# Semaphore waits of the pipelined conv block: the value-testing wait helper replaced by direct waits guarded by pair position

A Trainium2 kernel in raw Bass, reviewed for correctness before it was run.

## The reference

~~~python
import numpy as np
import jax
import jax.numpy as jnp
def _softmax(x, axis=-1):
    return jax.nn.softmax(x, axis=axis)
def _gelu(x):
    return jax.nn.gelu(x, approximate=True)
def _silu(x):
    return jax.nn.silu(x)
def _sigmoid(x):
    return jax.nn.sigmoid(x)
def _layernorm(x, axis=-1, eps=1e-5):
    m = jnp.mean(x, axis=axis, keepdims=True)
    v = jnp.var(x, axis=axis, keepdims=True)
    return (x - m) / jnp.sqrt(v + eps)
def _scatter_add(tgt, idx, src, axis=0):
    return tgt.at[idx].add(src)
def _segment_sum(src, seg, n):
    return jax.ops.segment_sum(src, seg, n)
kernel_name = 'mk_conv_seq_d1_conv_nchw128_a1e073'
def setup_inputs(seed: int = 0):
    np.random.seed(seed)
    _w = jnp.asarray
    def _rec_inputs():
        import jax
        import jax.numpy as jnp
        _gk = jax.random.key(seed)
        x = -0.000125 + 0.9999 * jax.random.normal(jax.random.fold_in(_gk, 1), (4, 128, 128, 512), jnp.float32)
        return x
    x = _rec_inputs()
    def _L0_conv_setup():
        import jax, jax.numpy as jnp
        import numpy as np
        EPS = 1e-06
        KH, KW = (3, 3)
        def _rmsnorm2d(x, g):
            ms = jnp.mean(jnp.square(x), axis=1, keepdims=True)
            return x * jax.lax.rsqrt(ms + EPS) * g[None, :, None, None]
        key = jax.random.key(seed)
        ks = jax.random.split(key, 5)
        B, C, F, T = (4, 128, 128, 512)
        H = 2 * C
        x = jax.random.normal(ks[0], (B, C, F, T), dtype=jnp.float32)
        g_norm = jnp.ones((C,), dtype=jnp.float32)
        w_in = jax.random.normal(ks[1], (2 * H, C), dtype=jnp.float32) * 0.05
        b_in = jnp.zeros((2 * H,), dtype=jnp.float32)
        w_dw = jax.random.normal(ks[2], (H, 1, KH, KW), dtype=jnp.float32) * 0.1
        b_dw = jnp.zeros((H,), dtype=jnp.float32)
        w_out = jax.random.normal(ks[3], (C, H), dtype=jnp.float32) * 0.05
        b_out = jnp.zeros((C,), dtype=jnp.float32)
        return {'x': x, 'g_norm': g_norm, 'w_in': w_in, 'b_in': b_in, 'w_dw': w_dw, 'b_dw': b_dw, 'w_out': w_out, 'b_out': b_out}
    _L0_conv_all = _L0_conv_setup()
    _L0_conv_in = {k: v for k, v in _L0_conv_all.items() if k in ('g_norm', 'w_in', 'b_in', 'w_dw', 'b_dw', 'w_out', 'b_out', )}
    del _L0_conv_all
    return {
        "x": x,
        "L0_conv_g_norm": _L0_conv_in["g_norm"],
        "L0_conv_w_in": _L0_conv_in["w_in"],
        "L0_conv_b_in": _L0_conv_in["b_in"],
        "L0_conv_w_dw": _L0_conv_in["w_dw"],
        "L0_conv_b_dw": _L0_conv_in["b_dw"],
        "L0_conv_w_out": _L0_conv_in["w_out"],
        "L0_conv_b_out": _L0_conv_in["b_out"],
    }
def reference(x, L0_conv_g_norm, L0_conv_w_in, L0_conv_b_in, L0_conv_w_dw, L0_conv_b_dw, L0_conv_w_out, L0_conv_b_out):
    import jax
    import jax.numpy as jnp
    def _L0_conv_ref(x, g_norm, w_in, b_in, w_dw, b_dw, w_out, b_out):
        import jax, jax.numpy as jnp
        import numpy as np
        EPS = 1e-06
        KH, KW = (3, 3)
        def _rmsnorm2d(x, g):
            ms = jnp.mean(jnp.square(x), axis=1, keepdims=True)
            return x * jax.lax.rsqrt(ms + EPS) * g[None, :, None, None]
        B, C, F, T = x.shape
        H = w_dw.shape[0]
        y = _rmsnorm2d(x, g_norm)
        ab = jnp.einsum('oc,bcft->boft', w_in, y) + b_in[None, :, None, None]
        a, b = (ab[:, :H], ab[:, H:])
        y = a * jax.nn.sigmoid(b)
        y = jax.lax.conv_general_dilated(y, w_dw, window_strides=(1, 1), padding=[((KH - 1) // 2, KH // 2), (KW - 1, 0)], dimension_numbers=('NCHW', 'OIHW', 'NCHW'), feature_group_count=H) + b_dw[None, :, None, None]
        y = jax.nn.silu(y)
        out = jnp.einsum('co,boft->bcft', w_out, y) + b_out[None, :, None, None]
        return x + out
    def _gn(v, G=32, eps=1e-5):
        B_, C_, H_, W_ = v.shape
        g = v.reshape(B_, G, C_ // G, H_, W_)
        m = jnp.mean(g, axis=(2, 3, 4), keepdims=True)
        s = jnp.var(g, axis=(2, 3, 4), keepdims=True)
        return ((g - m) / jnp.sqrt(s + eps)).reshape(v.shape)
    def _ln_c(v, eps=1e-6):
        m = jnp.mean(v, axis=1, keepdims=True)
        s = jnp.var(v, axis=1, keepdims=True)
        return (v - m) / jnp.sqrt(s + eps)
    def _ln_t(v, eps=1e-5):
        m = jnp.mean(v, axis=-1, keepdims=True)
        s = jnp.var(v, axis=-1, keepdims=True)
        return (v - m) / jnp.sqrt(s + eps)
    def _to_tokens(v):
        B_, C_, H_, W_ = v.shape
        return v.reshape(B_, C_, H_ * W_).transpose(0, 2, 1)
    def _from_tokens(t, like):
        B_, C_, H_, W_ = like.shape
        return t.transpose(0, 2, 1).reshape(B_, C_, H_, W_)
    x = _L0_conv_ref(x, L0_conv_g_norm, L0_conv_w_in, L0_conv_b_in, L0_conv_w_dw, L0_conv_b_dw, L0_conv_w_out, L0_conv_b_out)
    return x
_drawn_inputs = setup_inputs
def setup_inputs(seed=0):
    import zlib
    import numpy as np
    out = dict(_drawn_inputs(seed))
    spreads = {'L0_conv_g_norm': (1.0, 0.6),
     'L0_conv_b_in': (0.0, 0.8),
     'L0_conv_b_dw': (0.0, 0.1),
     'L0_conv_b_out': (0.0, 0.1)}
    factors = {}
    for name, (base, spread) in spreads.items():
        noise = np.random.default_rng([zlib.crc32(name.encode()), seed]).standard_normal(out[name].shape)
        drawn = base * np.exp(spread * noise) if base else spread * noise
        out[name] = jnp.asarray(drawn.astype(out[name].dtype))
    for name, factor in factors.items():
        out[name] = (out[name] * factor).astype(out[name].dtype)
    return out
~~~

## The kernel before

This version passed the check below.

~~~python
import concourse.bass as bass
from concourse import mybir
from contextlib import ExitStack
EPS = 1e-6
KH, KW = 3, 3
ROWS = 2
STEPS = 8
YRING = 4
MID_TAPS = [(1, kw) for kw in range(KW)]
SIDE_TAPS = [(2, kw) for kw in range(KW)] + [(0, kw) for kw in range(KW)]
class Step:
    def __init__(self, image, group, k, pairs, images):
        self.image, self.group, self.k, self.pairs, self.images = image, group, k, pairs, images
        self.static = isinstance(image, int) and isinstance(group, int)
    def pair(self, lag):
        return Pair(self, self.k - lag)
class Pair:
    def __init__(self, step, off):
        self.step, self.off = step, off
        self.slot = off % STEPS
        if step.static:
            at = step.image * step.pairs + step.group * STEPS + off
            self.exists = 0 <= at < step.images * step.pairs
        else:
            self.exists = True
    def count(self, per_pair, more):
        s = self.step
        return (s.image * s.pairs + s.group * STEPS) * per_pair + (self.off * per_pair + more)
    def laps(self, more):
        s = self.step
        return (s.image * (s.pairs // STEPS) + s.group) * 16 + (self.off // STEPS + more) * 16
    def first_of_image(self):
        return isinstance(self.step.group, int) and (self.step.group * STEPS + self.off) % self.step.pairs == 0
    def last_of_image(self):
        return isinstance(self.step.group, int) and (self.step.group * STEPS + self.off + 1) % self.step.pairs == 0
    def place(self):
        s = self.step
        at = s.group * STEPS + self.off
        if isinstance(s.group, int) and s.group * STEPS + self.off < 0:
            return s.image - 1, at + s.pairs
        if s.static and at >= s.pairs:
            return s.image + at // s.pairs, at % s.pairs
        return s.image, at
def wait(engine, sem, value):
    if not isinstance(value, int) or value > 0:
        engine.wait_ge(sem, value)
def run_steps(engine, images, pairs, body):
    groups = pairs // STEPS
    def group(image, g):
        for k in range(STEPS):
            body(Step(image, g, k, pairs, images))
    group(0, 0)
    with engine.Fori(1, groups) as g:
        group(0, g)
    with engine.Fori(1, images) as image:
        group(image, 0)
        with engine.Fori(1, groups) as g:
            group(image, g)
    group(images, 0)
def conv_block(nc, x, g_norm, w_in_t, b_in, w_dw, b_dw, w_out_t, b_out, out):
    fp32, f32r = mybir.dt.float32, mybir.dt.float32r
    ALU, ACT = mybir.AluOpType, mybir.ActivationFunctionType
    B, C, F, T = x.shape
    HB = w_dw.shape[1]
    PAIRS = F // ROWS
    BLK = T // 128
    TP = T + KW + 1
    PAD = KW - 1
    x_v = x.rearrange("b c f t -> b c (f t)")
    out_v = out.rearrange("b c f t -> b c (f t)")
    PT = ROWS * T
    ctx = ExitStack()
    with ctx:
        def sb(name, shape, dt=fp32):
            return ctx.enter_context(nc.sbuf_tensor(name, shape, dt))
        def ps(name, shape):
            return ctx.enter_context(nc.psum_tensor(name, shape, fp32))
        def sem(name):
            return ctx.enter_context(nc.semaphore(name))
        ident = sb("ident", [128, 128])
        ident_r = sb("ident_r", [128, 128], f32r)
        ones = sb("ones", [128, 2])
        neg_half = sb("neg_half", [128, ROWS * BLK])
        unit = sb("unit", [128, ROWS * BLK])
        g_sb = sb("g_sb", [128, 1])
        win = sb("win", [128, 2 * HB * 128])
        win_hi = sb("win_hi", [128, 2 * HB * 128], f32r)
        win_lo = sb("win_lo", [128, 2 * HB * 128], f32r)
        wout = sb("wout", [128, HB, 128])
        wout_hi = sb("wout_hi", [128, HB, 128], f32r)
        wout_lo = sb("wout_lo", [128, HB, 128], f32r)
        wdw = sb("wdw", [128, HB, KH * KW])
        diag = sb("diag", [128, 128])
        diag_hi = sb("diag_hi", [128, HB, len(MID_TAPS), 128], f32r)
        diag_lo = sb("diag_lo", [128, HB, len(MID_TAPS), 128], f32r)
        bin_sb = sb("bin_sb", [128, 2 * HB])
        bin_half = sb("bin_half", [128, 2 * HB])
        bdw_sb = sb("bdw_sb", [128, HB])
        bout_sb = sb("bout_sb", [128, 1])
        xr = sb("xr", [128, STEPS, PT])
        xsq = sb("xsq", [128, 2, PT])
        ms_sb = sb("ms_sb", [128, 2, ROWS * BLK])
        rinv = sb("rinv", [128, ROWS * BLK])
        rinv_hi = sb("rinv_hi", [128, 2, ROWS * BLK], f32r)
        rinv_lo = sb("rinv_lo", [128, 2, ROWS * BLK], f32r)
        xn = sb("xn", [128, 2, T])
        xn_hi = sb("xn_hi", [128, 2, T], f32r)
        xn_lo = sb("xn_lo", [128, 2, T], f32r)
        th = sb("th", [128, 2, HB, T])
        ah = sb("ah", [128, 2, HB, T])
        y = sb("y", [128, HB, YRING * ROWS, TP])
        y_hi = sb("y_hi", [128, HB, 2 * ROWS, TP], f32r)
        y_lo = sb("y_lo", [128, HB, 2 * ROWS, TP], f32r)
        z = sb("z", [128, HB, PT])
        z_hi = sb("z_hi", [128, HB, 2, PT], f32r)
        z_lo = sb("z_lo", [128, HB, 2, PT], f32r)
        o = sb("o", [128, 2, T])
        p_norm = ps("p_norm", [128, T])
        p_b = ps("p_b", [128, T])
        p_a = ps("p_a", [128, T])
        p_o = ps("p_o", [128, T])
        p_conv = [ps(f"p_conv{h}", [128, ROWS, T]) for h in range(HB)]
        weights_loaded = sem("weights_loaded")
        ident_zero, ident_ready = sem("ident_zero"), sem("ident_ready")
        setup = sem("setup")
        weights_ready = sem("weights_ready")
        x_loaded = [sem(f"x_loaded{i}") for i in range(STEPS)]
        stored = [sem(f"stored{i}") for i in range(STEPS)]
        sq_ready, ms_ready, ms_read = sem("sq_ready"), sem("ms_ready"), sem("ms_read")
        pow_ready, rhi_ready, rinv_ready = sem("pow_ready"), sem("rhi_ready"), sem("rinv_ready")
        bc_ready = sem("bc_ready")
        xn_ready, xn_hi_ready, xn_lo_ready = sem("xn_ready"), sem("xn_hi_ready"), sem("xn_lo_ready")
        b_ready, a_ready, th_ready, ah_ready = sem("b_ready"), sem("a_ready"), sem("th_ready"), sem("ah_ready")
        y_ready, y_hi_ready, y_lo_ready = sem("y_ready"), sem("y_hi_ready"), sem("y_lo_ready")
        conv_ready = sem("conv_ready")
        tap_done = sem("tap_done")
        z_ready, z_hi_ready, z_lo_ready = sem("z_ready"), sem("z_hi_ready"), sem("z_lo_ready")
        p_o_ready, o_ready, out_ready = sem("p_o_ready"), sem("o_ready"), sem("out_ready")
        NT = len(SIDE_TAPS)
        LOADS = 7
        block = ctx.enter_context(nc.Block())
        @block.sync
        def _(sp):
            for dst, src in ((win[:, :], w_in_t), (g_sb[:, :], g_norm), (bin_sb[:, :], b_in),
                             (wdw[:, :, :], w_dw), (bdw_sb[:, :], b_dw), (wout[:, :, :], w_out_t),
                             (bout_sb[:, :], b_out)):
                sp.dma_start(dst, src).then_inc(weights_loaded, 16)
            def body(s):
                q, p = s.pair(STEPS), s.pair(0)
                if q.exists:
                    image, at = q.place()
                    wait(sp, out_ready, q.count(2, 2))
                    sp.dma_start(out_v[bass.ds(image, 1), :, bass.ds(at * PT, PT)].rearrange("o c n -> c (o n)"),
                                 xr[:, q.slot, :]).then_inc(stored[q.slot], 16)
                if p.exists:
                    image, at = p.place()
                    wait(sp, stored[p.slot], p.laps(0))
                    sp.dma_start(xr[:, p.slot, :],
                                 x_v[bass.ds(image, 1), :, bass.ds(at * PT, PT)].rearrange("o c n -> c (o n)")
                                 ).then_inc(x_loaded[p.slot], 16)
            run_steps(sp, B, PAIRS, body)
            for i in range(STEPS):
                sp.wait_ge(stored[i], 16 * B * PAIRS // STEPS)
        @block.gpsimd
        def _(pool):
            nc.gpsimd.memset(ident[:, :], 0.0).then_inc(ident_zero, 1)
            pool.wait_ge(ident_zero, 1)
            nc.gpsimd.affine_select(out=ident[:, :], in_=ident[:, :], compare_op=ALU.not_equal, fill=1.0,
                                    base=0, pattern=[[-1, 128]], channel_multiplier=1).then_inc(ident_ready, 1)
            nc.gpsimd.memset(neg_half[:, :], -0.5).then_inc(ident_ready, 1)
            nc.gpsimd.memset(unit[:, :], 1.0).then_inc(ident_ready, 1)
            pool.wait_ge(ident_ready, 3)
            def rinv_parts(p):
                if not p.exists:
                    return
                wait(pool, ms_read, p.count(1, 1))
                wait(pool, bc_ready, p.count(2, -2))
                nc.gpsimd.tensor_tensor(rinv[:, :], ms_sb[:, p.slot % 2, :], neg_half[:, :], ALU.pow
                                        ).then_inc(pow_ready, 1)
                wait(pool, pow_ready, p.count(1, 1))
                nc.gpsimd.tensor_tensor(rinv_hi[:, p.slot % 2, :], rinv[:, :], unit[:, :], ALU.mult
                                        ).then_inc(rhi_ready, 1)
                wait(pool, rhi_ready, p.count(1, 1))
                nc.gpsimd.tensor_tensor(rinv_lo[:, p.slot % 2, :], rinv[:, :],
                                        rinv_hi[:, p.slot % 2, :].bitcast(fp32), ALU.subtract
                                        ).then_inc(rinv_ready, 1)
            def y_low(p, r):
                if not p.exists:
                    return
                wait(pool, y_hi_ready, p.count(2, r + 1))
                a, b = (p.slot % YRING) * ROWS + r, (p.slot % 2) * ROWS + r
                nc.gpsimd.tensor_tensor(y_lo[:, :, b, PAD:PAD + T], y[:, :, a, PAD:PAD + T],
                                        y_hi[:, :, b, PAD:PAD + T].bitcast(fp32), ALU.subtract
                                        ).then_inc(y_lo_ready, 1)
            def xn_low(p, r):
                if not p.exists:
                    return
                wait(pool, xn_hi_ready, p.count(2, r + 1))
                nc.gpsimd.tensor_tensor(xn_lo[:, r, :], xn[:, r, :], xn_hi[:, r, :].bitcast(fp32),
                                        ALU.subtract).then_inc(xn_lo_ready, 1)
            def z_low(p, h):
                if not p.exists:
                    return
                wait(pool, z_hi_ready, p.count(2, h + 1))
                nc.gpsimd.tensor_tensor(z_lo[:, h, p.slot % 2, :], z[:, h, :],
                                        z_hi[:, h, p.slot % 2, :].bitcast(fp32), ALU.subtract
                                        ).then_inc(z_lo_ready, 1)
            def add_x(p, r):
                if not p.exists:
                    return
                wait(pool, o_ready, p.count(2, r + 1))
                xs = xr[:, p.slot, r * T:(r + 1) * T]
                nc.gpsimd.tensor_tensor(xs, o[:, r, :], xs, ALU.add).then_inc(out_ready, 1)
            def body(s):
                y_low(s.pair(3), 1)
                add_x(s.pair(6), 0)
                z_low(s.pair(5), 1)
                rinv_parts(s.pair(0))
                xn_low(s.pair(1), 0)
                y_low(s.pair(2), 0)
                add_x(s.pair(6), 1)
                z_low(s.pair(4), 0)
                xn_low(s.pair(1), 1)
            run_steps(pool, B, PAIRS, body)
        @block.scalar
        def _(act):
            act.wait_ge(weights_ready, 1)
            def square(p):
                if not p.exists:
                    return
                wait(act, x_loaded[p.slot], p.laps(1))
                wait(act, ms_ready, p.count(1, -1))
                nc.scalar.activation(xsq[:, p.slot % 2, :], xr[:, p.slot, :], ACT.Square).then_inc(sq_ready, 1)
            def xn_high(p, r):
                if not p.exists:
                    return
                wait(act, xn_ready, p.count(2, r + 1))
                wait(act, a_ready, p.count(4, 2 * r - 2))
                nc.scalar.activation(xn_hi[:, r, :], xn[:, r, :], ACT.Copy).then_inc(xn_hi_ready, 1)
            def gate_inputs(p, r, h):
                if not p.exists:
                    return
                wait(act, y_ready, p.count(2, r - 1))
                wait(act, b_ready, p.count(4, 2 * r + h + 1))
                nc.scalar.activation(th[:, r, h, :], p_b[:, :], ACT.Tanh, bias=bin_half[:, HB + h:HB + h + 1],
                                     scale=0.5).then_inc(th_ready, 1)
                wait(act, a_ready, p.count(4, 2 * r + h + 1))
                nc.scalar.activation(ah[:, r, h, :], p_a[:, :], ACT.Identity, bias=bin_half[:, h:h + 1],
                                     scale=0.5).then_inc(ah_ready, 1)
            def y_high(p, r):
                if not p.exists:
                    return
                wait(act, y_ready, p.count(2, r + 1))
                wait(act, conv_ready, p.count(2, -2))
                a, b = (p.slot % YRING) * ROWS + r, (p.slot % 2) * ROWS + r
                nc.scalar.activation(y_hi[:, :, b, PAD:PAD + T], y[:, :, a, PAD:PAD + T], ACT.Copy
                                     ).then_inc(y_hi_ready, 1)
            def silu(p, h):
                if not p.exists:
                    return
                wait(act, tap_done, p.count(2 * NT, (h + 1) * NT))
                wait(act, z_lo_ready, p.count(2, h - 1))
                nc.scalar.activation(z[:, h, :], p_conv[h][:, :, :].rearrange("p r t -> p (r t)"), ACT.Silu,
                                     bias=bdw_sb[:, h:h + 1]).then_inc(z_ready, 1)
            def z_high(p, h):
                if not p.exists:
                    return
                wait(act, z_ready, p.count(2, h + 1))
                wait(act, p_o_ready, p.count(2, -2))
                nc.scalar.activation(z_hi[:, h, p.slot % 2, :], z[:, h, :], ACT.Copy).then_inc(z_hi_ready, 1)
            def projected(p, r):
                if not p.exists:
                    return
                wait(act, p_o_ready, p.count(2, r + 1))
                wait(act, out_ready, p.count(2, r - 1))
                nc.scalar.activation(o[:, r, :], p_o[:, :], ACT.Identity, bias=bout_sb[:, 0:1]
                                     ).then_inc(o_ready, 1)
            def body(s):
                y_high(s.pair(3), 1)
                gate_inputs(s.pair(2), 0, 0)
                silu(s.pair(5), 1)
                square(s.pair(0))
                gate_inputs(s.pair(2), 0, 1)
                z_high(s.pair(5), 1)
                xn_high(s.pair(1), 0)
                projected(s.pair(6), 1)
                y_high(s.pair(2), 0)
                gate_inputs(s.pair(2), 1, 0)
                silu(s.pair(4), 0)
                gate_inputs(s.pair(2), 1, 1)
                z_high(s.pair(4), 0)
                xn_high(s.pair(1), 1)
                projected(s.pair(5), 0)
            run_steps(act, B, PAIRS, body)
        @block.vector
        def _(dve):
            n = [0]
            def link(ins):
                n[0] += 1
                ins.then_inc(setup, 1)
                dve.wait_ge(setup, n[0])
            def split(hi, lo, src):
                link(nc.vector.tensor_copy(hi, src))
                link(nc.vector.tensor_tensor(lo, src, hi.bitcast(fp32), ALU.subtract))
            nc.vector.memset(ones[:, :], 1.0)
            nc.vector.memset(y[:, :, :, 0:PAD], 0.0)
            nc.vector.memset(y_hi[:, :, :, 0:PAD].bitcast(fp32), 0.0)
            link(nc.vector.memset(y_lo[:, :, :, 0:PAD].bitcast(fp32), 0.0))
            dve.wait_ge(weights_loaded, 16 * LOADS)
            dve.wait_ge(ident_ready, 3)
            link(nc.vector.tensor_copy(ident_r[:, :], ident[:, :]))
            link(nc.vector.tensor_scalar(bin_half[:, :], bin_sb[:, :], 0.5, None, ALU.mult))
            link(nc.vector.tensor_scalar(win[:, :], win[:, :], g_sb[:, 0:1], None, ALU.mult))
            split(win_hi[:, :], win_lo[:, :], win[:, :])
            split(wout_hi[:, :, :], wout_lo[:, :, :], wout[:, :, :])
            for h in range(HB):
                for i, (kh, kw) in enumerate(MID_TAPS):
                    tap = kh * KW + kw
                    link(nc.vector.tensor_scalar(diag[:, :], ident[:, :], wdw[:, h, tap:tap + 1], None, ALU.mult))
                    split(diag_hi[:, h, i, :], diag_lo[:, h, i, :], diag[:, :])
            nc.vector.memset(diag[:, 0:1], 0.0).then_inc(weights_ready, 1)
            def mean_squares(p):
                if not p.exists:
                    return
                wait(dve, ms_ready, p.count(1, 1))
                wait(dve, rinv_ready, p.count(1, -1))
                nc.vector.tensor_scalar(ms_sb[:, p.slot % 2, :], p_norm[:, 0:ROWS * BLK], 1.0 / C, EPS,
                                        ALU.mult, ALU.add).then_inc(ms_read, 1)
            def normalise(p, r):
                if not p.exists:
                    return
                wait(dve, bc_ready, p.count(2, r + 1))
                wait(dve, xn_lo_ready, p.count(2, r - 1))
                nc.vector.tensor_tensor(xn[:, r, :], xr[:, p.slot, r * T:(r + 1) * T], p_norm[:, :],
                                        ALU.mult).then_inc(xn_ready, 1)
            def gate(p, r):
                if not p.exists:
                    return
                wait(dve, th_ready, p.count(4, 2 * r + 2))
                wait(dve, ah_ready, p.count(4, 2 * r + 2))
                wait(dve, y_lo_ready, p.count(2, r - 7))
                nc.vector.scalar_tensor_tensor(out=y[:, :, (p.slot % YRING) * ROWS + r, PAD:PAD + T],
                                               in0=th[:, r, :, :], scalar=1.0, in1=ah[:, r, :, :],
                                               op0=ALU.add, op1=ALU.mult).then_inc(y_ready, 1)
            def taps(p, h, which):
                if not p.exists:
                    return
                for i in which:
                    kh, kw = SIDE_TAPS[i]
                    if i == 0:
                        wait(dve, conv_ready, p.count(2, h + 1))
                        if not (p.step.static and not p.step.pair(p.step.k - p.off - 1).exists):
                            wait(dve, y_ready, p.count(2, 4))
                    else:
                        wait(dve, tap_done, p.count(2 * NT, h * NT + i))
                    rows = [r for r in range(ROWS)
                            if not (kh == 0 and r == 0 and p.first_of_image())
                            and not (kh == 2 and r == ROWS - 1 and p.last_of_image())]
                    at = [((p.slot % YRING) * ROWS + r + kh - 1) % (YRING * ROWS) for r in rows]
                    runs = [(rows[0], at[0], len(rows))]
                    if len(rows) == 2 and at[1] != at[0] + 1:
                        runs = [(rows[0], at[0], 1), (rows[1], at[1], 1)]
                    tap = kh * KW + kw
                    for r, a, k in runs:
                        acc = p_conv[h][:, r:r + k, :]
                        last = nc.vector.scalar_tensor_tensor(
                            out=acc, in0=y[:, h, a:a + k, kw:kw + T], scalar=wdw[:, h, tap:tap + 1],
                            in1=acc, op0=ALU.mult, op1=ALU.add)
                    last.then_inc(tap_done, 1)
            def body(s):
                normalise(s.pair(1), 0)
                taps(s.pair(4), 0, range(0, NT // 2))
                gate(s.pair(2), 0)
                mean_squares(s.pair(0))
                taps(s.pair(4), 0, range(NT // 2, NT))
                normalise(s.pair(1), 1)
                taps(s.pair(4), 1, range(0, NT // 2))
                gate(s.pair(2), 1)
                taps(s.pair(4), 1, range(NT // 2, NT))
            run_steps(dve, B, PAIRS, body)
        @block.tensor
        def _(pe):
            pe.wait_ge(weights_ready, 1)
            def three_pass(psum, parts):
                todo = [m for w_hi, w_lo, v_hi, v_lo in parts for m in ((w_lo, v_hi), (w_hi, v_hi), (w_hi, v_lo))]
                for i, (w, v) in enumerate(todo):
                    last = nc.tensor.matmul(psum, w, v, start=(i == 0), stop=(i == len(todo) - 1))
                return last
            def sum_squares(p):
                if not p.exists:
                    return
                wait(pe, sq_ready, p.count(1, 1))
                wait(pe, xn_ready, p.count(2, -1))
                for j in range(ROWS * BLK):
                    last = nc.tensor.matmul(p_norm[:, j:j + 1], xsq[:, p.slot % 2, j * 128:(j + 1) * 128],
                                            ones[:, 0:1], start=True, stop=True)
                last.then_inc(ms_ready, 1)
            def broadcast(p, r):
                if not p.exists:
                    return
                wait(pe, rinv_ready, p.count(1, 1))
                wait(pe, xn_ready, p.count(2, r))
                if r == 1 and not (p.step.static and not p.step.pair(p.step.k - p.off - 1).exists):
                    wait(pe, ms_read, p.count(1, 2))
                for j in range(BLK):
                    col = r * BLK + j
                    psum = p_norm[:, j * 128:(j + 1) * 128]
                    nc.tensor.matmul(psum, rinv_hi[:, p.slot % 2, col:col + 1].to_broadcast([128, 128]),
                                     ident_r[:, :], start=True, stop=False)
                    last = nc.tensor.matmul(psum, rinv_lo[:, p.slot % 2, col:col + 1].to_broadcast([128, 128]),
                                            ident_r[:, :], start=False, stop=True)
                last.then_inc(bc_ready, 1)
            def project_in(p, r, h):
                if not p.exists:
                    return
                wait(pe, xn_hi_ready, p.count(2, r + 1))
                wait(pe, xn_lo_ready, p.count(2, r + 1))
                for psum, m, free, ready in ((p_b, HB + h, th_ready, b_ready), (p_a, h, ah_ready, a_ready)):
                    wait(pe, free, p.count(4, 2 * r + h))
                    cols = slice(m * 128, (m + 1) * 128)
                    three_pass(psum[:, :], [(win_hi[:, cols], win_lo[:, cols], xn_hi[:, r, :], xn_lo[:, r, :])]
                               ).then_inc(ready, 1)
            def conv(p, h):
                if not p.exists:
                    return
                wait(pe, y_hi_ready, p.count(2, 2))
                wait(pe, y_lo_ready, p.count(2, 2))
                wait(pe, z_ready, p.count(2, h - 1))
                for r in range(ROWS):
                    b = (p.slot % 2) * ROWS + r
                    last = three_pass(p_conv[h][:, r, :],
                                      [(diag_hi[:, h, i, :], diag_lo[:, h, i, :],
                                        y_hi[:, h, b, kw:kw + T], y_lo[:, h, b, kw:kw + T])
                                       for i, (kh, kw) in enumerate(MID_TAPS)])
                last.then_inc(conv_ready, 1)
            def project_out(p, r):
                if not p.exists:
                    return
                wait(pe, z_hi_ready, p.count(2, 2))
                wait(pe, z_lo_ready, p.count(2, 2))
                wait(pe, o_ready, p.count(2, r))
                cols = slice(r * T, (r + 1) * T)
                three_pass(p_o[:, :], [(wout_hi[:, h, :], wout_lo[:, h, :], z_hi[:, h, p.slot % 2, cols],
                                        z_lo[:, h, p.slot % 2, cols]) for h in range(HB)]
                           ).then_inc(p_o_ready, 1)
            def body(s):
                broadcast(s.pair(1), 0)
                project_in(s.pair(2), 0, 0)
                project_out(s.pair(6), 1)
                project_in(s.pair(2), 0, 1)
                sum_squares(s.pair(0))
                conv(s.pair(4), 1)
                broadcast(s.pair(1), 1)
                project_in(s.pair(2), 1, 0)
                project_out(s.pair(5), 0)
                project_in(s.pair(2), 1, 1)
                conv(s.pair(3), 0)
            run_steps(pe, B, PAIRS, body)
def kernel(x, L0_conv_g_norm, L0_conv_w_in, L0_conv_b_in, L0_conv_w_dw, L0_conv_b_dw, L0_conv_w_out, L0_conv_b_out):
    import numpy as np
    import concourse.bacc as bacc
    from concourse.bass_utils import run_bass_kernel_spmd
    x = np.ascontiguousarray(x)
    C = x.shape[1]
    H = L0_conv_w_dw.shape[0]
    HB = H // 128
    arrays = {
        "x": x,
        "g_norm": np.ascontiguousarray(L0_conv_g_norm).reshape(C, 1),
        "w_in_t": np.ascontiguousarray(np.asarray(L0_conv_w_in).T),
        "b_in": np.ascontiguousarray(np.asarray(L0_conv_b_in).reshape(2 * HB, 128).T),
        "w_dw": np.ascontiguousarray(np.asarray(L0_conv_w_dw).reshape(HB, 128, KH * KW).transpose(1, 0, 2)),
        "b_dw": np.ascontiguousarray(np.asarray(L0_conv_b_dw).reshape(HB, 128).T),
        "w_out_t": np.ascontiguousarray(np.asarray(L0_conv_w_out).T.reshape(HB, 128, C).transpose(1, 0, 2)),
        "b_out": np.ascontiguousarray(L0_conv_b_out).reshape(C, 1),
    }
    nc = bacc.Bacc("TRN2", target_bir_lowering=False, num_devices=1)
    args = [nc.dram_tensor(name, a.shape, mybir.dt.from_np(a.dtype), kind="ExternalInput").ap()
            for name, a in arrays.items()]
    out = nc.dram_tensor("out", x.shape, mybir.dt.float32, kind="ExternalOutput").ap()
    conv_block(nc, *args, out)
    r = run_bass_kernel_spmd(nc, [arrays], core_ids=[0])
    return r.results[0]["out"]
~~~

## The change

The module-level helper that dropped a wait when its target was a non-positive integer is removed, and every engine now calls `wait_ge` directly. Waits whose target would be zero or negative for the first pairs are guarded by a new `Pair.follows(n)`, which asks whether at least n pairs precede this one. In steps with loop-variable indices it asserts that this always holds and returns True. `project_in` is also written out as two explicit halves, one for `p_b` and one for `p_a`, in place of a loop over tuples. The aim is to state why a wait is absent without changing the pipeline.

~~~diff
--- before.py
+++ after.py
@@ -25,8 +25,14 @@
             self.exists = True
     def count(self, per_pair, more):
         s = self.step
         return (s.image * s.pairs + s.group * STEPS) * per_pair + (self.off * per_pair + more)
+    def follows(self, n):
+        s = self.step
+        if s.static:
+            return s.image * s.pairs + s.group * STEPS + self.off >= n
+        assert STEPS + self.off >= n
+        return True
     def laps(self, more):
         s = self.step
         return (s.image * (s.pairs // STEPS) + s.group) * 16 + (self.off // STEPS + more) * 16
     def first_of_image(self):
@@ -40,11 +46,8 @@
             return s.image - 1, at + s.pairs
         if s.static and at >= s.pairs:
             return s.image + at // s.pairs, at % s.pairs
         return s.image, at
-def wait(engine, sem, value):
-    if not isinstance(value, int) or value > 0:
-        engine.wait_ge(sem, value)
 def run_steps(engine, images, pairs, body):
     groups = pairs // STEPS
     def group(image, g):
         for k in range(STEPS):
@@ -148,14 +151,15 @@
             def body(s):
                 q, p = s.pair(STEPS), s.pair(0)
                 if q.exists:
                     image, at = q.place()
-                    wait(sp, out_ready, q.count(2, 2))
+                    sp.wait_ge(out_ready, q.count(2, 2))
                     sp.dma_start(out_v[bass.ds(image, 1), :, bass.ds(at * PT, PT)].rearrange("o c n -> c (o n)"),
                                  xr[:, q.slot, :]).then_inc(stored[q.slot], 16)
                 if p.exists:
                     image, at = p.place()
-                    wait(sp, stored[p.slot], p.laps(0))
+                    if p.follows(STEPS):
+                        sp.wait_ge(stored[p.slot], p.laps(0))
                     sp.dma_start(xr[:, p.slot, :],
                                  x_v[bass.ds(image, 1), :, bass.ds(at * PT, PT)].rearrange("o c n -> c (o n)")
                                  ).then_inc(x_loaded[p.slot], 16)
             run_steps(sp, B, PAIRS, body)
@@ -172,44 +176,45 @@
             pool.wait_ge(ident_ready, 3)
             def rinv_parts(p):
                 if not p.exists:
                     return
-                wait(pool, ms_read, p.count(1, 1))
-                wait(pool, bc_ready, p.count(2, -2))
+                pool.wait_ge(ms_read, p.count(1, 1))
+                if p.follows(2):
+                    pool.wait_ge(bc_ready, p.count(2, -2))
                 nc.gpsimd.tensor_tensor(rinv[:, :], ms_sb[:, p.slot % 2, :], neg_half[:, :], ALU.pow
                                         ).then_inc(pow_ready, 1)
-                wait(pool, pow_ready, p.count(1, 1))
+                pool.wait_ge(pow_ready, p.count(1, 1))
                 nc.gpsimd.tensor_tensor(rinv_hi[:, p.slot % 2, :], rinv[:, :], unit[:, :], ALU.mult
                                         ).then_inc(rhi_ready, 1)
-                wait(pool, rhi_ready, p.count(1, 1))
+                pool.wait_ge(rhi_ready, p.count(1, 1))
                 nc.gpsimd.tensor_tensor(rinv_lo[:, p.slot % 2, :], rinv[:, :],
                                         rinv_hi[:, p.slot % 2, :].bitcast(fp32), ALU.subtract
                                         ).then_inc(rinv_ready, 1)
             def y_low(p, r):
                 if not p.exists:
                     return
-                wait(pool, y_hi_ready, p.count(2, r + 1))
+                pool.wait_ge(y_hi_ready, p.count(2, r + 1))
                 a, b = (p.slot % YRING) * ROWS + r, (p.slot % 2) * ROWS + r
                 nc.gpsimd.tensor_tensor(y_lo[:, :, b, PAD:PAD + T], y[:, :, a, PAD:PAD + T],
                                         y_hi[:, :, b, PAD:PAD + T].bitcast(fp32), ALU.subtract
                                         ).then_inc(y_lo_ready, 1)
             def xn_low(p, r):
                 if not p.exists:
                     return
-                wait(pool, xn_hi_ready, p.count(2, r + 1))
+                pool.wait_ge(xn_hi_ready, p.count(2, r + 1))
                 nc.gpsimd.tensor_tensor(xn_lo[:, r, :], xn[:, r, :], xn_hi[:, r, :].bitcast(fp32),
                                         ALU.subtract).then_inc(xn_lo_ready, 1)
             def z_low(p, h):
                 if not p.exists:
                     return
-                wait(pool, z_hi_ready, p.count(2, h + 1))
+                pool.wait_ge(z_hi_ready, p.count(2, h + 1))
                 nc.gpsimd.tensor_tensor(z_lo[:, h, p.slot % 2, :], z[:, h, :],
                                         z_hi[:, h, p.slot % 2, :].bitcast(fp32), ALU.subtract
                                         ).then_inc(z_lo_ready, 1)
             def add_x(p, r):
                 if not p.exists:
                     return
-                wait(pool, o_ready, p.count(2, r + 1))
+                pool.wait_ge(o_ready, p.count(2, r + 1))
                 xs = xr[:, p.slot, r * T:(r + 1) * T]
                 nc.gpsimd.tensor_tensor(xs, o[:, r, :], xs, ALU.add).then_inc(out_ready, 1)
             def body(s):
                 y_low(s.pair(3), 1)
@@ -227,53 +232,60 @@
             act.wait_ge(weights_ready, 1)
             def square(p):
                 if not p.exists:
                     return
-                wait(act, x_loaded[p.slot], p.laps(1))
-                wait(act, ms_ready, p.count(1, -1))
+                act.wait_ge(x_loaded[p.slot], p.laps(1))
+                if p.follows(2):
+                    act.wait_ge(ms_ready, p.count(1, -1))
                 nc.scalar.activation(xsq[:, p.slot % 2, :], xr[:, p.slot, :], ACT.Square).then_inc(sq_ready, 1)
             def xn_high(p, r):
                 if not p.exists:
                     return
-                wait(act, xn_ready, p.count(2, r + 1))
-                wait(act, a_ready, p.count(4, 2 * r - 2))
+                act.wait_ge(xn_ready, p.count(2, r + 1))
+                if p.follows(1):
+                    act.wait_ge(a_ready, p.count(4, 2 * r - 2))
                 nc.scalar.activation(xn_hi[:, r, :], xn[:, r, :], ACT.Copy).then_inc(xn_hi_ready, 1)
             def gate_inputs(p, r, h):
                 if not p.exists:
                     return
-                wait(act, y_ready, p.count(2, r - 1))
-                wait(act, b_ready, p.count(4, 2 * r + h + 1))
+                if p.follows(1):
+                    act.wait_ge(y_ready, p.count(2, r - 1))
+                act.wait_ge(b_ready, p.count(4, 2 * r + h + 1))
                 nc.scalar.activation(th[:, r, h, :], p_b[:, :], ACT.Tanh, bias=bin_half[:, HB + h:HB + h + 1],
                                      scale=0.5).then_inc(th_ready, 1)
-                wait(act, a_ready, p.count(4, 2 * r + h + 1))
+                act.wait_ge(a_ready, p.count(4, 2 * r + h + 1))
                 nc.scalar.activation(ah[:, r, h, :], p_a[:, :], ACT.Identity, bias=bin_half[:, h:h + 1],
                                      scale=0.5).then_inc(ah_ready, 1)
             def y_high(p, r):
                 if not p.exists:
                     return
-                wait(act, y_ready, p.count(2, r + 1))
-                wait(act, conv_ready, p.count(2, -2))
+                act.wait_ge(y_ready, p.count(2, r + 1))
+                if p.follows(2):
+                    act.wait_ge(conv_ready, p.count(2, -2))
                 a, b = (p.slot % YRING) * ROWS + r, (p.slot % 2) * ROWS + r
                 nc.scalar.activation(y_hi[:, :, b, PAD:PAD + T], y[:, :, a, PAD:PAD + T], ACT.Copy
                                      ).then_inc(y_hi_ready, 1)
             def silu(p, h):
                 if not p.exists:
                     return
-                wait(act, tap_done, p.count(2 * NT, (h + 1) * NT))
-                wait(act, z_lo_ready, p.count(2, h - 1))
+                act.wait_ge(tap_done, p.count(2 * NT, (h + 1) * NT))
+                if p.follows(1):
+                    act.wait_ge(z_lo_ready, p.count(2, h - 1))
                 nc.scalar.activation(z[:, h, :], p_conv[h][:, :, :].rearrange("p r t -> p (r t)"), ACT.Silu,
                                      bias=bdw_sb[:, h:h + 1]).then_inc(z_ready, 1)
             def z_high(p, h):
                 if not p.exists:
                     return
-                wait(act, z_ready, p.count(2, h + 1))
-                wait(act, p_o_ready, p.count(2, -2))
+                act.wait_ge(z_ready, p.count(2, h + 1))
+                if p.follows(2):
+                    act.wait_ge(p_o_ready, p.count(2, -2))
                 nc.scalar.activation(z_hi[:, h, p.slot % 2, :], z[:, h, :], ACT.Copy).then_inc(z_hi_ready, 1)
             def projected(p, r):
                 if not p.exists:
                     return
-                wait(act, p_o_ready, p.count(2, r + 1))
-                wait(act, out_ready, p.count(2, r - 1))
+                act.wait_ge(p_o_ready, p.count(2, r + 1))
+                if p.follows(1):
+                    act.wait_ge(out_ready, p.count(2, r - 1))
                 nc.scalar.activation(o[:, r, :], p_o[:, :], ACT.Identity, bias=bout_sb[:, 0:1]
                                      ).then_inc(o_ready, 1)
             def body(s):
                 y_high(s.pair(3), 1)
@@ -321,25 +333,28 @@
             nc.vector.memset(diag[:, 0:1], 0.0).then_inc(weights_ready, 1)
             def mean_squares(p):
                 if not p.exists:
                     return
-                wait(dve, ms_ready, p.count(1, 1))
-                wait(dve, rinv_ready, p.count(1, -1))
+                dve.wait_ge(ms_ready, p.count(1, 1))
+                if p.follows(2):
+                    dve.wait_ge(rinv_ready, p.count(1, -1))
                 nc.vector.tensor_scalar(ms_sb[:, p.slot % 2, :], p_norm[:, 0:ROWS * BLK], 1.0 / C, EPS,
                                         ALU.mult, ALU.add).then_inc(ms_read, 1)
             def normalise(p, r):
                 if not p.exists:
                     return
-                wait(dve, bc_ready, p.count(2, r + 1))
-                wait(dve, xn_lo_ready, p.count(2, r - 1))
+                dve.wait_ge(bc_ready, p.count(2, r + 1))
+                if p.follows(1):
+                    dve.wait_ge(xn_lo_ready, p.count(2, r - 1))
                 nc.vector.tensor_tensor(xn[:, r, :], xr[:, p.slot, r * T:(r + 1) * T], p_norm[:, :],
                                         ALU.mult).then_inc(xn_ready, 1)
             def gate(p, r):
                 if not p.exists:
                     return
-                wait(dve, th_ready, p.count(4, 2 * r + 2))
-                wait(dve, ah_ready, p.count(4, 2 * r + 2))
-                wait(dve, y_lo_ready, p.count(2, r - 7))
+                dve.wait_ge(th_ready, p.count(4, 2 * r + 2))
+                dve.wait_ge(ah_ready, p.count(4, 2 * r + 2))
+                if p.follows(4):
+                    dve.wait_ge(y_lo_ready, p.count(2, r - 7))
                 nc.vector.scalar_tensor_tensor(out=y[:, :, (p.slot % YRING) * ROWS + r, PAD:PAD + T],
                                                in0=th[:, r, :, :], scalar=1.0, in1=ah[:, r, :, :],
                                                op0=ALU.add, op1=ALU.mult).then_inc(y_ready, 1)
             def taps(p, h, which):
@@ -347,13 +362,13 @@
                     return
                 for i in which:
                     kh, kw = SIDE_TAPS[i]
                     if i == 0:
-                        wait(dve, conv_ready, p.count(2, h + 1))
+                        dve.wait_ge(conv_ready, p.count(2, h + 1))
                         if not (p.step.static and not p.step.pair(p.step.k - p.off - 1).exists):
-                            wait(dve, y_ready, p.count(2, 4))
+                            dve.wait_ge(y_ready, p.count(2, 4))
                     else:
-                        wait(dve, tap_done, p.count(2 * NT, h * NT + i))
+                        dve.wait_ge(tap_done, p.count(2 * NT, h * NT + i))
                     rows = [r for r in range(ROWS)
                             if not (kh == 0 and r == 0 and p.first_of_image())
                             and not (kh == 2 and r == ROWS - 1 and p.last_of_image())]
                     at = [((p.slot % YRING) * ROWS + r + kh - 1) % (YRING * ROWS) for r in rows]
@@ -388,21 +403,23 @@
                 return last
             def sum_squares(p):
                 if not p.exists:
                     return
-                wait(pe, sq_ready, p.count(1, 1))
-                wait(pe, xn_ready, p.count(2, -1))
+                pe.wait_ge(sq_ready, p.count(1, 1))
+                if p.follows(1):
+                    pe.wait_ge(xn_ready, p.count(2, -1))
                 for j in range(ROWS * BLK):
                     last = nc.tensor.matmul(p_norm[:, j:j + 1], xsq[:, p.slot % 2, j * 128:(j + 1) * 128],
                                             ones[:, 0:1], start=True, stop=True)
                 last.then_inc(ms_ready, 1)
             def broadcast(p, r):
                 if not p.exists:
                     return
-                wait(pe, rinv_ready, p.count(1, 1))
-                wait(pe, xn_ready, p.count(2, r))
+                pe.wait_ge(rinv_ready, p.count(1, 1))
+                if p.follows(1) or r:
+                    pe.wait_ge(xn_ready, p.count(2, r))
                 if r == 1 and not (p.step.static and not p.step.pair(p.step.k - p.off - 1).exists):
-                    wait(pe, ms_read, p.count(1, 2))
+                    pe.wait_ge(ms_read, p.count(1, 2))
                 for j in range(BLK):
                     col = r * BLK + j
                     psum = p_norm[:, j * 128:(j + 1) * 128]
                     nc.tensor.matmul(psum, rinv_hi[:, p.slot % 2, col:col + 1].to_broadcast([128, 128]),
@@ -412,21 +429,27 @@
                 last.then_inc(bc_ready, 1)
             def project_in(p, r, h):
                 if not p.exists:
                     return
-                wait(pe, xn_hi_ready, p.count(2, r + 1))
-                wait(pe, xn_lo_ready, p.count(2, r + 1))
-                for psum, m, free, ready in ((p_b, HB + h, th_ready, b_ready), (p_a, h, ah_ready, a_ready)):
-                    wait(pe, free, p.count(4, 2 * r + h))
-                    cols = slice(m * 128, (m + 1) * 128)
-                    three_pass(psum[:, :], [(win_hi[:, cols], win_lo[:, cols], xn_hi[:, r, :], xn_lo[:, r, :])]
-                               ).then_inc(ready, 1)
+                pe.wait_ge(xn_hi_ready, p.count(2, r + 1))
+                pe.wait_ge(xn_lo_ready, p.count(2, r + 1))
+                if p.follows(1) or r or h:
+                    pe.wait_ge(th_ready, p.count(4, 2 * r + h))
+                cols = slice((HB + h) * 128, (HB + h + 1) * 128)
+                three_pass(p_b[:, :], [(win_hi[:, cols], win_lo[:, cols], xn_hi[:, r, :], xn_lo[:, r, :])]
+                           ).then_inc(b_ready, 1)
+                if p.follows(1) or r or h:
+                    pe.wait_ge(ah_ready, p.count(4, 2 * r + h))
+                cols = slice(h * 128, (h + 1) * 128)
+                three_pass(p_a[:, :], [(win_hi[:, cols], win_lo[:, cols], xn_hi[:, r, :], xn_lo[:, r, :])]
+                           ).then_inc(a_ready, 1)
             def conv(p, h):
                 if not p.exists:
                     return
-                wait(pe, y_hi_ready, p.count(2, 2))
-                wait(pe, y_lo_ready, p.count(2, 2))
-                wait(pe, z_ready, p.count(2, h - 1))
+                pe.wait_ge(y_hi_ready, p.count(2, 2))
+                pe.wait_ge(y_lo_ready, p.count(2, 2))
+                if p.follows(1):
+                    pe.wait_ge(z_ready, p.count(2, h - 1))
                 for r in range(ROWS):
                     b = (p.slot % 2) * ROWS + r
                     last = three_pass(p_conv[h][:, r, :],
                                       [(diag_hi[:, h, i, :], diag_lo[:, h, i, :],
@@ -435,11 +458,12 @@
                 last.then_inc(conv_ready, 1)
             def project_out(p, r):
                 if not p.exists:
                     return
-                wait(pe, z_hi_ready, p.count(2, 2))
-                wait(pe, z_lo_ready, p.count(2, 2))
-                wait(pe, o_ready, p.count(2, r))
+                pe.wait_ge(z_hi_ready, p.count(2, 2))
+                pe.wait_ge(z_lo_ready, p.count(2, 2))
+                if p.follows(1) or r:
+                    pe.wait_ge(o_ready, p.count(2, r))
                 cols = slice(r * T, (r + 1) * T)
                 three_pass(p_o[:, :], [(wout_hi[:, h, :], wout_lo[:, h, :], z_hi[:, h, p.slot % 2, cols],
                                         z_lo[:, h, p.slot % 2, cols]) for h in range(HB)]
                            ).then_inc(p_o_ready, 1)
~~~

## The check

The check is the build for the chip, then a run in the instruction-level simulator with its race detector on. The run must end, and the outputs must be finite and agree with the reference within bounds. The ways it can end:

A. it passes
B. a data race: two accesses to the same memory (SBUF, PSUM or DRAM) that nothing orders, a PSUM bank conflict among them
C. a semaphore race: a wait that different increments can meet, or an increment or clear that is not ordered with a wait and can change what the wait sees
D. deadlock or hang: instructions wait on each other for ever, whether the build finds the cycle, the simulator stops, or the run times out
E. NaN or inf turns up in an output or on the way
F. wrong values: finite, but they differ from the reference by more than the check allows
G. a read of memory that was never written or still holds another tile's data, or an access out of bounds
H. the build refuses the kernel: no space, an operand or instruction that the hardware rules do not allow, or a check of the builder such as low-precision accumulation
I. the chip stops the program with an error

## The review, before the run

The change touches no buffer, access pattern or increment. It can only break the kernel by dropping a needed wait, adding an impossible one, tripping the new assert, leaving a call to the deleted `wait`, or reordering instructions. Below, i is the global pair index.

**Dropped or added waits in static steps.** The old rule emitted a wait when the target was above 0. Each guard is compared with that rule:
- `stored`, `p.laps(0)`: 0 for i = 0..7. `follows(STEPS)` is false there. In `group(images, 0)` the load pair does not exist, so the two agree.
- `bc_ready`, `conv_ready`, `p_o_ready` with `count(2, -2)`: 2i−2 is positive from i = 2, and the guard is `follows(2)`.
- `ms_ready`, `rinv_ready` with `count(1, -1)`: i−1 is positive from i = 2, and the guard is `follows(2)`.
- `a_ready` with `count(4, 2 * r - 2)`: i = 0 gives −2 and 0, i = 1 gives 2 and 4. The guard is `follows(1)`.
- `y_ready`, `z_lo_ready`, `out_ready`, `xn_lo_ready`, `z_ready` with 2i + (r or h) − 1: i = 0 gives −1 and 0, i = 1 gives at least 1. The guard is `follows(1)`.
- `sum_squares` on `xn_ready`: 2i−1, guard `follows(1)`.
- `gate` on `y_lo_ready`, `p.count(2, r - 7)`: i = 3, r = 1 gives 0, and i = 4, r = 0 gives 1. `follows(4)` is exact.
- `broadcast` on `xn_ready` and `project_out` on `o_ready`, 2i+r: zero only at i = 0, r = 0. The guard `p.follows(1) or r` is exact.
- `project_in` on `th_ready` and `ah_ready`, 4i+2r+h: zero only at i = r = h = 0. The guard `p.follows(1) or r or h` is exact.

**Waits now without a guard.** All targets are at least 1 for an existing pair. Examples are `ms_read` at i+1, `p.laps(1)` at 16 in the first group, `tap_done` at 12i+6h+i_tap with i_tap ≥ 1, `y_ready` at 2i+4, and `q.count(2, 2)`. The two older `static` conditions around `y_ready` in `taps` and `ms_read` in `broadcast` are unchanged.

**Dynamic steps.** The old helper always waited here because the target was not an int. `follows` returns True, so the same wait is emitted. The first dynamic group has g = 1, so the smallest position is 8 + off, which is what `assert STEPS + self.off >= n` tests. The tightest cases:
- SP load, off 0: 8 ≥ 8.
- `z_high(s.pair(5), 1)`, off −5 at k = 0: 3 ≥ 2.
- `projected` and `project_out` at lag 6: 2 ≥ 1.
- `gate` at lag 2: 6 ≥ 4.
- `y_high` at lag 3: 5 ≥ 2.
- `silu` at lag 5: 3 ≥ 1; `conv` at lag 4: 4 ≥ 1.

The store pair at lag 8 never calls `follows`. With `group(image, 0)`, image ≥ 1 gives at least 64 earlier pairs per image, so the assert is conservative there.

**Drain group.** `group(images, 0)` is static with image = B. `follows` computes B·64 + off, which is far above every n, so all waits remain.

**Leftover names.** Every `wait(` call on SP, Pool, ACT, DVE and PE appears in the diff. None still uses the deleted helper. `follows` sits in `Pair` and is only reached after the `exists` test.

**`project_in` unrolled.** The order is still wait `th_ready`, the `HB + h` columns into `p_b`, `b_ready`; then wait `ah_ready`, the `h` columns into `p_a`, `a_ready`. Columns, banks and start/stop flags match the loop.

**Buffers, PSUM, numerics.** The `p_norm`, `p_a`, `p_b`, `p_o` and `p_conv` handovers, the y ring and the hi/lo splits keep the same producers, consumers and counts. The emitted instruction streams should be identical to those that passed.

The place deserving least trust is the `follows(4)` boundary in `gate`, since its offset of −7 is the least obvious; the numbers close it.

A 97%, B 0.6%, C 0.5%, D 0.6%, E 0.1%, F 0.3%, G 0.1%, H 0.7%, I 0.1%.

Forecast: A.

## The result

The version passed the check.

## Why

The diff changes how the code decides which waits to emit and how they are spelled. It touches no increment, access pattern or engine order. The old version passed, so the question is whether each wait survives exactly where the old helper emitted one. The sizes are F = 128 and ROWS = 2, so PAIRS = 64, with STEPS = 8 and B = 4. Below, i is the global pair index.

**Static pairs.** The old rule dropped an integer target at or below 0. Each new guard turns true at the first i with a positive target:
- `p.count(2, -2)` is 0 at i = 1 and 2 at i = 2, and its guard is `follows(2)`.
- `p.count(4, 2 * r - 2)` is at most 0 at i = 0 and at least 2 at i = 1, and its guard is `follows(1)`.
- `p.count(2, r - 7)` in `gate` is 0 at i = 3, r = 1 and 1 at i = 4, r = 0, and its guard is `follows(4)`.
- `p.laps(0)` is 0 for the eight pairs of the first group, and its guard is `follows(STEPS)`.

**`project_in`.** The target 4i+2r+h is zero only at i = r = h = 0, and `p.follows(1) or r or h` says the same. By the code, its `or h` is load-bearing. Without `or h`, the h = 1 matmuls of pair 0 would write `p_b` without waiting for `th_ready` to reach 1. The Tanh for h = 0 may still be reading that bank. At i = 0 the `project_out(s.pair(6), 1)` between the two calls does not exist, and the `xn_hi_ready` and `xn_lo_ready` targets are already met. That would be a data race on `p_b` (not run). Written out as two halves, the function keeps the old order: `th_ready`, `p_b`, `b_ready`, then `ah_ready`, `p_a`, `a_ready`.

**Loop-variable pairs.** The old helper always waited there, because the target was not an int. `follows` returns True there after `assert STEPS + self.off >= n`. The first dynamic group has g = 1, so position 8 + off is the true minimum. The SP load meets it with 8 ≥ 8, `z_high(s.pair(5), 1)` with 3 ≥ 2, and `projected(s.pair(6), 1)` with 2 ≥ 1. A guard too large for its lag would have stopped the build at the assert (not run).

**Drain group.** `group(images, 0)` is static with group 0 and image 4. `follows` includes `s.image * s.pairs`, so it tests 256 + off and keeps every wait. Leaving that term out would have made `p.follows(1)` false for the drained pairs. It would have dropped, among others, the `out_ready` wait that guards `o` in `projected` (not run).

**Unguarded waits.** Every target left bare is at least 1 for a pair that exists. `ms_read` and `pow_ready` need i+1, `x_loaded` starts at 16, and the `tap_done` wait in `taps`, for a tap index of 1 or more, starts at 1.

**Leftover calls.** Every call of the deleted `wait` on the five engines appears as a removed line, so none is left to raise a NameError.

The evidence is one pass before and one pass after. No emitted instruction listing is printed, so identical streams are a reading of the code. Nothing shows what `wait_ge` does with a target of 0 or below, because neither version emits one in a static step. No run leaves a guard out, so the pass does not show which of them are needed.

## On a chip

Nothing shown ran on a chip, so what remains open is what was open before the change, since the code gives the same waits and increments. By the Trainium skill's "PSUM — Partial Sum Buffer", two engines on the same bank and quadrant at once raise an error and mostly give wrong data, so the handovers of `p_norm`, `p_a`, `p_b`, `p_o` and `p_conv` are among the places where a chip run would test the ordering. The chip's own results for Tanh and Silu are also untested by anything shown.

## The review in hindsight

The review was right. The deciding step was to write each old target as a formula in i, r and h and compare its first positive value with the new guard. It then treated static, loop-variable and drain steps separately.

Two details are loose, and neither affects the result. "image ≥ 1 gives at least 64 earlier pairs per image" ignores the lag; at lag 6 there are 58, still far above every n.

It also gave least trust to `follows(4)` in `gate`, yet a slip that dropped that wait would probably not have raced. On the Vector engine, `taps(s.pair(4), 0, range(0, NT // 2))` stands before `gate(s.pair(2), 0)`. When `gate` handles pair 4, those taps handle pair 2 and wait for `conv_ready` to reach 5. The matching `conv` had waited for `y_lo_ready` to reach 6, while `gate` asks for only 1 or 2. The guards in `project_in` deserved the scrutiny more, since nothing else orders the second write of `p_b` for pair 0.

## What to carry to other kernels

When a rule that tests a wait's value is replaced by a guard on position, write each target as a formula in the trip index and check that the guard turns true exactly where the target first becomes positive. Do this separately for fully static steps, for steps with loop variables, and for the drain steps whose image or group index lies past the end. Then check that each target left without a guard is positive on its first trip and that no call of the removed helper remains.
